# A change to a kernel

A Trainium2 kernel in raw Bass. Each change is traced through the code before it is run; then its result is given, and at the end why.

## The inputs

From the reference program:

~~~python
kernel_name = 'mk_sandwich_d1_jaxref_r8_afa092'
_drawn_inputs = setup_inputs
def setup_inputs(seed: int=0):
    np.random.seed(seed)
    _w = jnp.asarray
    def _L0_attn_setup():
        import jax, jax.numpy as jnp
        import numpy as np
        B, S, E, H = (4, 512, 128, 16)
        D = E // H
        def _phi(x):
            return jax.nn.elu(x) + 1.0
        key = jax.random.key(seed)
        k1, k2, k3 = jax.random.split(key, 3)
        x = jax.random.normal(k1, (B, S, E), dtype=jnp.float32)
        W_qkv = jax.random.normal(k2, (E, 3 * E), dtype=jnp.float32) * E ** (-0.5)
        b_qkv = jnp.zeros((3 * E,), dtype=jnp.float32)
        W_proj = jax.random.normal(k3, (E, E), dtype=jnp.float32) * E ** (-0.5)
        b_proj = jnp.zeros((E,), dtype=jnp.float32)
        return {'x': x, 'W_qkv': W_qkv, 'b_qkv': b_qkv, 'W_proj': W_proj, 'b_proj': b_proj}
    _L0_attn_in = _L0_attn_setup()
    def _L0_ffn_setup():
        import jax, jax.numpy as jnp
        import numpy as np
        EPS = 1e-05
        LN_EPS = 1e-05
        NUM_EXPERTS = 8
        TOP_K = 2
        HIDDEN = 128
        INTER = 256
        def _swiglu(x, wg, wu, wd):
            return jax.nn.silu(x @ wg) * (x @ wu) @ wd
        key = jax.random.key(seed)
        ks = jax.random.split(key, 10)
        B, S, H, I, E = (8, 512, HIDDEN, INTER, NUM_EXPERTS)
        std_h = 1.0 / np.sqrt(H)
        std_i = 1.0 / np.sqrt(I)
        return {'x': jax.random.normal(ks[0], (B, S, H), dtype=jnp.float32), 'ln_scale': jnp.ones((H,), dtype=jnp.float32), 'ln_bias': jnp.zeros((H,), dtype=jnp.float32), 'gate_w': jax.random.normal(ks[1], (E, H), dtype=jnp.float32) * 0.01, 'Wg': jax.random.normal(ks[2], (E, H, I), dtype=jnp.float32) * std_h, 'Wu': jax.random.normal(ks[3], (E, H, I), dtype=jnp.float32) * std_h, 'Wd': jax.random.normal(ks[4], (E, I, H), dtype=jnp.float32) * std_i, 'sWg': jax.random.normal(ks[5], (H, I), dtype=jnp.float32) * std_h, 'sWu': jax.random.normal(ks[6], (H, I), dtype=jnp.float32) * std_h, 'sWd': jax.random.normal(ks[7], (I, H), dtype=jnp.float32) * std_i}
    _L0_ffn_in = _L0_ffn_setup()
    _d = {'L0_attn_x': _L0_attn_in['x'], 'L0_attn_W_qkv': _L0_attn_in['W_qkv'], 'L0_attn_b_qkv': _L0_attn_in['b_qkv'], 'L0_attn_W_proj': _L0_attn_in['W_proj'], 'L0_attn_b_proj': _L0_attn_in['b_proj'], 'L0_ffn_ln_scale': _L0_ffn_in['ln_scale'], 'L0_ffn_ln_bias': _L0_ffn_in['ln_bias'], 'L0_ffn_gate_w': _L0_ffn_in['gate_w'], 'L0_ffn_Wg': _L0_ffn_in['Wg'], 'L0_ffn_Wu': _L0_ffn_in['Wu'], 'L0_ffn_Wd': _L0_ffn_in['Wd'], 'L0_ffn_sWg': _L0_ffn_in['sWg'], 'L0_ffn_sWu': _L0_ffn_in['sWu'], 'L0_ffn_sWd': _L0_ffn_in['sWd']}
    _x0 = _d['L0_attn_x']
    _d['L0_attn_x'] = jax.random.normal(jax.random.fold_in(jax.random.key(seed), 1), (8, 1024, 128), dtype=_x0.dtype)
    del _x0
    return _d
def setup_inputs(seed=0):
    import zlib
    import numpy as np
    out = dict(_drawn_inputs(seed))
    spreads = {'L0_attn_b_qkv': (0.0, 0.1),
     'L0_attn_b_proj': (0.0, 0.1),
     'L0_ffn_ln_scale': (1.0, 0.2),
     'L0_ffn_ln_bias': (0.0, 0.1)}
    factors = {}
    for name, (base, spread) in spreads.items():
        noise = np.random.default_rng([zlib.crc32(name.encode()), seed]).standard_normal(out[name].shape)
        drawn = base * np.exp(spread * noise) if base else spread * noise
        out[name] = jnp.asarray(drawn.astype(out[name].dtype))
    for name, factor in factors.items():
        out[name] = (out[name] * factor).astype(out[name].dtype)
    return out
~~~

## The kernel

This version passes the check below. Parts that the changes do not touch are left out, as marked.

~~~python
import concourse.bass as bass
from concourse import mybir
from contextlib import ExitStack
import itertools
import math
P = 128
E = 128
B, S = 8, 1024
NT = S // P
HEADS, D = 16, 8
INTER = 256
IC = INTER // P
NE = 8
TOK = B * S
# ... lines 15 to 17 left out
QU = 8
# ... lines 19 to 30 left out
TILES = 2
# ... lines 32 to 39 left out
L_ORDER = ("e", "e", "e", "e", "s", "s", "s", "s", "e", "e", "e", "e")
PER_STEP = len(ORDER)
PLAIN_STEP = B + 1
PLAIN = (PLAIN_STEP - MIX) * PER_STEP
# ... lines 44 to 50 stand in the diff
FIRST_DONE = N1 + NE
SECOND_DONE = 64
LN_EPS = 1e-5
EPS = 1e-5
# ... lines 55 to 82 left out
FIRST_XNORM = 4
STAGES = 7
ROWS_AT = (4, 5)
LAST_ROWS_AT = (3, 5)
# ... lines 87 to 94 stand in the diff
L_WEIGHTS_AT = (63, 64, 65, 67, 68)
Y_EVERY = 4
Y_EVERY_LAST = 8
Y_BEHIND = 3
# ... lines 99 to 118 left out
def program(nc, x, w_qkv, b_qkv, w_proj, b_proj, ln_scale, ln_bias, gate_w, wg, wu, wd, swg, swu, swd, out):
    f32, f32r, bf16, i32 = mybir.dt.float32, mybir.dt.float32r, mybir.dt.bfloat16, mybir.dt.int32
    ALU, ACT, AX = mybir.AluOpType, mybir.ActivationFunctionType, mybir.AxisListType
# ... lines 122 to 127 left out
    routed_v = routed_dram[0:2 * TOK, :].rearrange("(b p t) f -> b p (t f)", b=B, p=P)
    ctx = ExitStack()
    with ctx:
        def sb(name, shape, dt=f32):
            return ctx.enter_context(nc.sbuf_tensor(name, shape, dt))
        def pb(name):
            return ctx.enter_context(nc.psum_tensor(name, [P, 512], f32))
        def sem(name):
            return ctx.enter_context(nc.semaphore(name))
        wqkv = sb("wqkv", [P, 3 * E])
        wgu = [sb("wgu_slots", [P, NE, 2 * INTER]), sb("pair_rows", [P, NE, 2 * INTER])]
        wdn = sb("wdn", [P, NE, IC * E])
        swgu = sb("swgu", [P, 2 * INTER])
        swdn = sb("swdn", [P, IC * E])
# ... lines 142 to 161 left out
        tok2 = sb("tok2", [P, B * NT])
# ... lines 163 to 165 left out
        keep = sb("keep", [P, B, KEEP])
        gu_stage = keep[:, B - 2:B, 0:NE // 2 * 2 * INTER]
# ... lines 168 to 188 left out
        sum_r, gap_r, mean_r, var_r = (sb(f"{i}_r", [P, 2 * NT]) for i in ("sum", "gap", "mean", "var"))
        ve_a, nt_a, r_a = (sb(f"{i}_a", [P, NT]) for i in ("ve", "nt", "r"))
# ... lines 191 to 193 left out
        ve = sb("ve", [P, 2 * NT])
        nt_ = sb("nt_", [P, 2 * NT])
# ... lines 196 to 217 left out
        xb = [wgu[0][:, WSLOTS:NE, :].rearrange("p e n -> p (e n)")[:, 0:HALF * TILES * ROW].rearrange("p (t n) -> p t n", n=ROW),
              sb("xb1", [P, HALF * TILES, ROW])]
        yb = [wgu[1][:, 2 * i:2 * i + 2, :].rearrange("p e n -> p (e n)").rearrange("p (t n) -> p t n", n=E) for i in range(YB)]
# ... lines 221 to 251 left out
        own_f = sb("own_f", [P, GROUPS])
        own_i = sb("own_i", [P, GROUPS], i32)
        before_i = sb("before_i", [P, GROUPS], i32)
        unit_pack = sb("unit_pack", [P, GROUPS], i32)
        unit_ef = sb("unit_ef", [P, TABLE])
        unit_w = sb("unit_w", [P, TABLE], i32)
# ... lines 258 to 264 stand in the diff
        bank_p = [pb("bank_p0"), pb("bank_p1")]
        bank_g = [pb("bank_g0"), pb("bank_g1")]
        bank_h = [pb("bank_h0"), pb("bank_h1")]
        ring = [bank_g[0], bank_h[0], bank_g[1], bank_h[1]]
        gate_banks, up_banks = [bank_g[0], bank_p[0]], [bank_h[0], bank_p[1]]
        row_banks, y_banks = [bank_g[1], bank_t[0]], [bank_h[1], bank_t[1]]
        alone_row_banks, alone_y_banks = [bank_g[1], bank_p[0]], [bank_h[1], bank_p[1]]
        w_loaded, sw_loaded, ew_loaded = sem("w_loaded"), sem("sw_loaded"), sem("ew_loaded")
# ... lines 273 to 278 left out
        setup = sem("setup")
        setup_ps = sem("setup_ps")
        zero_rows, bias_set, xn_dve = sem("zero_rows"), sem("bias_set"), sem("xn_dve")
        attn_ps, xnT_ps, q_ps, kv_ps, sum_ps = sem("attn_ps"), sem("xnT_ps"), sem("q_ps"), sem("kv_ps"), sem("sum_ps")
        uT_ps, logit_ps, rank_ps = sem("uT_ps"), sem("logit_ps"), sem("rank_ps")
        gate_ps, up_ps, y_ps, xbT_ps = sem("gate_ps"), sem("up_ps"), sem("y_ps"), sem("xbT_ps")
        sgate_ps, sup_ps, sy_ps = sem("sgate_ps"), sem("sup_ps"), sem("sy_ps")
        xnT_sb, q_exp, kv_exp, uT_sb, r_done = sem("xnT_sb"), sem("q_exp"), sem("kv_exp"), sem("uT_sb"), sem("r_done")
# ... lines 287 to 293 stand in the diff
        u_dve, u_act, xn_act = sem("u_dve"), sem("u_act"), sem("xn_act")
        logit_read, rank_read = sem("logit_read"), sem("rank_read")
        dve = sem("dve")
        sp_passed = sem("sp_passed")
        dve_passed, pool_passed = sem("dve_passed"), sem("pool_passed")
# ... lines 299 to 304 left out
        res_ready = sem("res_ready")
# ... lines 306 to 308 left out
        y_out = [[sem(f"y_out{i}_{t}") for t in range(TILES)] for i in range(YB)]
# ... lines 310 to 318 left out
        def w_unit(i):
            return wgu[0][:, i % WSLOTS, :]
# ... lines 321 to 338 left out
                return y_banks[0]
            return (y_banks if n >= PLAIN_UNIT else alone_y_banks)[n % 2]
        def sy_bank(m, half):
            return alone_y_banks[half] if m == B - 1 else y_banks[0]
# ... lines 343 to 348 stand in the diff
        def order(j):
            return ORDER if j + MIX < B else L_ORDER
        def slot_of(n):
            if n >= PLAIN_UNIT:
                return PLAIN + n - PLAIN_UNIT
            j, i = divmod(n, QU)
            return j * PER_STEP + [at for at, what in enumerate(order(j)) if what == "e"][i]
        def slots_of(step):
            j, shared, unit = step - MIX, 0, (step - MIX) * QU
            for i, what in enumerate(order(j) if step < PLAIN_STEP else ("e",) * QU):
# ... lines 359 to 367 left out
        def has(b):
            return 0 <= b < B
        block = ctx.enter_context(nc.Block())
        @block.sync
        def _(sp):
# ... lines 373 to 384 left out
            sp.dma_start(swgu[:, 0:INTER], swg).then_inc(sw_loaded, 16)
            sp.dma_start(swgu[:, INTER:2 * INTER], swu).then_inc(sw_loaded, 16)
            sp.dma_start(swdn[:, :].rearrange("p (c n) -> p c n", c=IC), swd.rearrange("(c p) n -> p c n", p=P)).then_inc(sw_loaded, 16)
            load_x(2)
            load_x(3)
            for h in range(2):
                e = slice(h * NE // 2, (h + 1) * NE // 2)
                stage = gu_stage[:, h, :].rearrange("p (e n) -> p e n", e=NE // 2)
                sp.dma_start(stage[:, :, 0:INTER], wg[e, :, :].rearrange("e p n -> p e n")).then_inc(ew_loaded, 16)
                sp.dma_start(stage[:, :, INTER:2 * INTER], wu[e, :, :].rearrange("e p n -> p e n")).then_inc(ew_loaded, 16)
            for e in range(NE):
                sp.dma_start(wdn[:, e, :].rearrange("p (c n) -> p c n", c=IC), wd[e, :, :].rearrange("(c p) n -> p c n", p=P)).then_inc(ew_loaded, 16)
            sp.wait_ge(ew_loaded, 16 * (4 + NE))
# ... lines 398 to 404 left out
            for b in range(4, B):
                if b == 4:
                    sp.wait_ge(spare_in, 16)
                if b == B - 2:
# ... lines 409 to 425 left out
                if b >= SLOTS_C:
                    sp.wait_ge(pair_read, b - SLOTS_C + 1)
                sp.dma_start(pair(b).rearrange("p t c n -> p (t c n)"), routed_v[b, :, :]).then_inc(pair_in[b % SLOTS_C], 16)
            def load_last_pair():
                sp.wait_ge(pair_read, B - SLOTS_C)
                for done, at in ((pair_in[(B - 1) % SLOTS_C], slice(0, NT * E)), (pair_in_2, slice(NT * E, 2 * NT * E))):
                    sp.dma_start(pair(B - 1).rearrange("p t c n -> p (t c n)")[:, at], routed_v[B - 1, :, at]).then_inc(done, 16)
            def store(b):
                sp.wait_ge(res_ready, b + 1)
                sp.dma_start(out_v[b, :, :], kept(b, 0, NT * E)).then_inc(stored, 16)
            def store_last():
                mid = NT // 2 * E
                for i, (a, z) in enumerate(((0, mid), (mid, 2 * mid))):
                    sp.wait_ge(res_ready, B + i)
                    sp.dma_start(out_v[B - 1, :, a:z], kept(B - 1, a, z)).then_inc(stored, 16)
            def rows_landed(batches):
# ... lines 442 to 454 left out
            for n in range(UNITS):
# ... lines 456 to 464 left out
                for half in range(2):
                    if j < LISTS and i == (ROWS_AT if j < LISTS - 1 else LAST_ROWS_AT)[half]:
# ... lines 467 to 470 left out
                        rows_landed(min(j + 3, B))
                        for at in range(half * HALF, half * HALF + HALF):
                            load_unit((j + 1) * QU + at)
# ... lines 474 to 479 left out
                if n in C_LOAD_AT:
                    load_pair(C_LOAD_AT.index(n))
            y_landed(SECOND_DONE)
            for b in range(SUMMED, B - 1):
                load_pair(b)
            y_landed(UNITS)
            load_last_pair()
            for b in range(B - 1):
                store(b)
            store_last()
            sp.wait_ge(stored, 16 * (B + 1))
        @block.gpsimd
        def _(pool):
            g = nc.gpsimd
            n = [0]
            def link(ins):
                n[0] += 1
                ins.then_inc(setup, 1)
            link(g.memset(ident[:, :], 0.0))
            link(g.memset(ones[:, :], 1.0))
            link(g.memset(ones_bf[:, :], 1.0))
            link(g.memset(tri[:, :], 1.0))
            link(g.memset(head_mask[:, :], 1.0))
            link(g.memset(lower[:, :, :], 1.0))
            link(g.memset(took[:, 0:1], 0.0))
            link(g.memset(done[:, :], 0.0))
            link(g.memset(ends[:, 0:1], 0.0))
            link(g.memset(starts[:, :], float(NE * ((1 << SHIFT) + CAP))))
            for i in range(2):
                link(g.memset(u_row[i][:, :, E + 4:ROW], 0.0))
            link(g.memset(v1[:, :, E:E + 1], 1.0))
            link(g.memset(total[:, :], 0.0))
            link(g.memset(total_bf[:, :], 0.0))
            link(g.iota(rank_of[:, :], [[-1, NE]], base=NE, channel_multiplier=0, allow_small_or_imprecise_dtypes=True))
            for e in range(NE):
                link(g.memset(region[:, e:e + 1], float(e * CAP)))
            for e in range(NE):
                link(g.memset(expert_key[:, e:e + 1], float(e * ((1 << SHIFT) + CAP))))
            link(g.iota(first_row[:, :], [[W, N2]], base=0, channel_multiplier=0, allow_small_or_imprecise_dtypes=True))
            for i in range(QU):
                link(g.memset(powers[:, i:i + 1], float(NE ** i)))
            link(g.memset(unit_e[:, 0:2], 0.0))
            link(g.iota(tok2[:, :].rearrange("p (b t) -> p b t", b=B), [[2 * S, B], [2, NT]], base=0, channel_multiplier=2 * NT, allow_small_or_imprecise_dtypes=True))
            link(g.iota(unit_no[:, :], [[1, TABLE]], base=0, channel_multiplier=0, allow_small_or_imprecise_dtypes=True))
            pool.wait_ge(setup, n[0])
            link(g.affine_select(out=ident[:, :], in_=ident[:, :], compare_op=ALU.not_equal, fill=1.0, base=0, pattern=[[-1, P]], channel_multiplier=1))
            link(g.affine_select(out=tri[:, :], in_=tri[:, :], compare_op=ALU.is_gt, fill=0.0, base=0, pattern=[[1, P]], channel_multiplier=-1))
            link(g.affine_select(out=lower[:, :, :], in_=lower[:, :, :], compare_op=ALU.is_ge, fill=0.0, base=0, pattern=[[1, SEG], [-1, SEG]], channel_multiplier=0))
            link(g.affine_select(out=head_mask[:, :], in_=head_mask[:, :], compare_op=ALU.is_ge, fill=0.0, base=0, pattern=[[-D, HEADS]], channel_multiplier=1))
            pool.wait_ge(setup, n[0])
            g.affine_select(out=head_mask[:, :], in_=head_mask[:, :], compare_op=ALU.is_ge, fill=0.0, base=D - 1, pattern=[[D, HEADS]], channel_multiplier=-1).then_inc(consts, 1)
            pool.wait_ge(zero_rows, 2)
            link(g.iota(spare_rows[:, :, E:E + 1], [[2, TILES * NE], [0, 1]], base=2 * TOK + 2 * NE * W, channel_multiplier=2 * TILES * NE, allow_small_or_imprecise_dtypes=True))
# ... lines 533 to 544 stand in the diff
                t, c = divmod(i, 2)
                at = k * 2 * NT + i
                if at >= LANES:
                    pool.wait_ge(lane_out[i % LANES], 16 * (at // LANES))
                g.indirect_dma_start(slots_dram, bass.IndirectOffsetOnAxis(ap=slot_i[k % 2][:, c * NT + t:c * NT + t + 1], axis=0),
                                     u_row[k % 2][:, t, :], None).then_inc(lane_out[i % LANES], 16)
            def scatter_y(n):
# ... lines 552 to 554 left out
                for t in range(TILES):
                    pool.wait_ge(y_sb, TILES * n + t + 1)
                    at = TILES * k + t
                    g.indirect_dma_start(routed_dram, bass.IndirectOffsetOnAxis(ap=yi[:, h % (2 * YB), at:at + 1], axis=0), yb[h % YB][:, at, :], None).then_inc(y_out[h % YB][t], 16)
# ... lines 559 to 571 left out
        def _(pe):
# ... lines 573 to 591 left out
            def transpose_xn(f, halves=range(2)):
                pe.wait_ge(xn_act, of(f, 1, 1))
                for i in halves:
# ... lines 595 to 645 left out
            def shared(m, par, stage, tiles=range(4)):
# ... lines 647 to 670 left out
                if stage in (4, 6):
                    if first:
                        pe.wait_ge(centred, 1)
                    pe.wait_ge(shid_sb, of(m, 4, 2 * half + 2))
                    for t in tiles:
                        for c in range(IC):
                            last = mm(ring[k % 4][:, t * P:(t + 1) * P], hid_s[:, half, c, t * P:(t + 1) * P], swdn[:, c * E:(c + 1) * E], start=c == 0, stop=c == IC - 1)
# ... lines 678 to 693 left out
            def ranks(m):
# ... lines 695 to 697 left out
                mm(o, ones_bf[:, 0:P], total_bf[:, :].unsqueeze(1).to_broadcast([P, NT + 1, NE]), start=True, stop=False)
# ... lines 699 to 729 left out
            def group_experts():
                at = {i: 3 * (i if i >= 0 else QU + 2 + i) for i in range(-2, QU)}
                number = pe.snap(pack_reg, min_val=0, max_val=(1 << 3 * (QU + 2)) - 1)
                return {i: ((number >> at[i]) & (NE - 1)).with_bounds(min_val=0, max_val=NE - 1) for i in at}
# ... lines 734 to 740 left out
            def gate_up(k, n):
# ... lines 742 to 744 left out
                for bank, which, ready, read in ((gate_bank(k), 0, gate_ps, silu), (up_bank(k), 1, up_ps, hid_sb)):
                    if k % PER_STEP == 0 and f < B:
# ... lines 747 to 749 left out
                    for c in range(IC):
# ... lines 751 to 758 left out
            def y_bank_read(bank, done, count):
                if bank.name in read_of:
                    pe.wait_ge(*read_of[bank.name])
                read_of[bank.name] = done, count
            def down(n, e):
# ... lines 764 to 766 left out
                for t in range(TILES):
                    for c in range(IC):
                        last = mm(y_bank(n)[:, t * E:(t + 1) * E], hid[:, k % RING, c * W + t * P:c * W + (t + 1) * P],
                                  wdn[:, ds(e, 1), c * E:(c + 1) * E].rearrange("p e n -> p (e n)"), start=c == 0, stop=c == IC - 1)
                last.then_inc(y_ps, 1)
            def shared_down(k, m, half):
                pe.wait_ge(hid_sb, k + 1)
                y_bank_read(sy_bank(m, half), sy_sb, 2 * m + half + 1)
                for t in range(4):
                    for c in range(IC):
                        last = mm(sy_bank(m, half)[:, t * E:(t + 1) * E], hid[:, (k - 1 + c) % RING, t * P:(t + 1) * P], swdn[:, c * E:(c + 1) * E], start=c == 0, stop=c == IC - 1)
                last.then_inc(sy_ps, 1)
            def mixed(s):
# ... lines 780 to 782 left out
                slots = list(slots_of(s))
                kv, heads, rows = itertools.count(), itertools.count(first - DOWN_AFTER), itertools.count(first)
                if not has(s):
                    pe.wait_ge(att_sb, 4 * B)
                for what in HEAD:
                    if what == "d" and first:
                        n = next(heads)
                        down(n, e[n - first])
                    if what == "k" and has(s):
                        i = next(kv)
                        keys_values(s, range(i, i + 1))
                    if what == "x":
                        transpose_x(next(rows))
# ... lines 796 to 801 left out
                for i, (k, n, piece) in enumerate(slots):
# ... lines 803 to 837 left out
            for _ in range(WARM):
# ... lines 839 to 843 left out
            pe.wait_ge(sw_loaded, 16 * 3)
# ... lines 845 to 848 left out
            pe.wait_ge(centred, 2)
            for s in range(MIX, PLAIN_STEP):
                mixed(s)
            pe.wait_ge(att_sb, 4 * B)
            pe.wait_ge(uT_sb, 2 * B)
            pe.wait_ge(rank_read, B)
# ... lines 855 to 874 left out
            def sum_routed(b):
                for h in range(2):
                    mm(sum_banks(b)[h][:, :], ident[:, :], kept(b, (NT + 4 * h) * E, (NT + 4 * h + 4) * E), start=True, stop=False)
                for h in range(2):
                    if b == B - 1 and h:
# ... lines 880 to 885 left out
            pe.wait_ge(sy_sb, 2 * B)
            for b in range(SUMMED, B):
                sum_routed(b)
        @block.scalar
        def _(act):
            A = nc.scalar.activation
            def xnT_of(f, halves=range(2)):
                for i in halves:
# ... lines 894 to 974 left out
            for rows in (spare_rows, pad_rows[:, :, :]):
                A(rows.rearrange("p e n -> p (e n)"), minus1[:, 0:1].to_broadcast([P, n_zero]), ACT.Copy, scale=0.0).then_inc(zero_rows, 1)
# ... lines 977 to 983 left out
            def y_of(n):
# ... lines 985 to 989 left out
                for t in range(TILES):
                    at = TILES * k + t
                    A(yb[h % YB][:, at, :], y_bank(n)[:, t * E:(t + 1) * E], ACT.Copy, scale=yw[:, h % (2 * YB), at:at + 1]).then_inc(y_sb, 1)
# ... lines 993 to 995 left out
            def mixed(s):
                m, first = s - 1, (s - MIX) * QU
                slots = list(slots_of(s))
# ... lines 999 to 1002 left out
                kv, heads, rows = itertools.count(), itertools.count(first - DOWN_AFTER), itertools.count(first)
                for what in HEAD:
                    if what == "d" and first:
                        y_of(next(heads))
                    if what == "k" and has(s):
                        i = next(kv)
                        exps_kv(s, range(i, i + 1))
                    if what == "x":
                        x_of(next(rows))
                def down_read(i):
                    _, n_, piece_ = slots[i]
# ... lines 1014 to 1017 left out
                for i, (k, n, piece) in enumerate(slots):
# ... lines 1019 to 1042 left out
            def c_norm(g):
                first, batches = C_GROUPS[g]
                act.wait_ge(rc_ready, g + 1)
                for b in range(first, first + batches):
                    for t in range(NT):
                        y = kept(b, (NT + t) * E, (NT + t + 1) * E)
                        at = (b - first) * NT + t
                        ins = A(y, y, ACT.Copy, scale=r_c[:, g % 2, at:at + 1])
                        if t == NT - 1:
                            ins.then_inc(y_normed, 1)
                        yield
            def squares(b):
                i = b - SUMMED
                place = hid_s[:, i, :, :] if i < 2 else act_s[:, :, :]
                for h in range(2):
                    act.wait_ge(tail_ps, 2 * i + h + 1)
                    for t in range(4):
                        ins = A(place[:, h, t * E:(t + 1) * E], sum_banks(b)[h][:, t * E:(t + 1) * E], ACT.Square, accum_out=sq[:, i, 4 * h + t:4 * h + t + 1])
                ins.then_inc(sq_done, 1)
# ... lines 1062 to 1067 left out
            early_norm = {g: c_norm(g) for g in C_NORM_FROM}
# ... lines 1069 to 1078 left out
            for n in range(N1, UNITS):
                plain(n, UNITS)
                for g in early_norm:
                    if n >= C_NORM_FROM[g]:
                        for _ in range(C_NORM_STEP):
                            next(early_norm[g], None)
# ... lines 1085 to 1097 stand in the diff
            v = nc.vector
            base, n = [0], [0]
            def inc(ins):
                n[0] += 1
                ins.then_inc(dve, 1)
                return n[0]
            def wait(k=None):
                dv.wait_ge(dve, base[0] + (n[0] if k is None else k))
            def link(ins):
                inc(ins)
                wait()
            def rsqrt(dst, var, t):
                k = inc(v.tensor_scalar(dst.bitcast(i32), var.bitcast(i32), -0.5, float(0x5f3759df), ALU.mult, ALU.add))
                yield
                wait(k)
                k = inc(v.tensor_tensor(t, dst, dst, ALU.mult))
                yield
                wait(k)
                k = inc(v.tensor_tensor(t, t, var, ALU.mult))
                yield
                wait(k)
                k = inc(v.scalar_tensor_tensor(out=t, in0=t, scalar=-10.0 / 3.0, in1=t, op0=ALU.add, op1=ALU.mult))
                yield
                wait(k)
                k = inc(v.scalar_tensor_tensor(out=dst, in0=t, scalar=5.0, in1=dst, op0=ALU.add, op1=ALU.mult))
                yield
                wait(k)
                k = inc(v.tensor_tensor(t, dst, dst, ALU.mult))
                yield
                wait(k)
                k = inc(v.scalar_tensor_tensor(out=t, in0=t, scalar=-0.5 * THIRD ** 3, in1=var, op0=ALU.mult, op1=ALU.mult))
                yield
                wait(k)
                k = inc(v.scalar_tensor_tensor(out=dst, in0=t, scalar=1.5 * THIRD, in1=dst, op0=ALU.add, op1=ALU.mult))
                yield
                wait(k)
# ... lines 1134 to 1139 left out
            def moments(st, mean2, sums, gap, var, eps, k):
                wait(k)
                inc(v.scalar_tensor_tensor(out=sums, in0=st[:, :, 2], scalar=eps, in1=st[:, :, 5], op0=ALU.add, op1=ALU.add))
                k = inc(v.tensor_tensor(gap, st[:, :, 1], st[:, :, 4], ALU.subtract))
# ... lines 1144 to 1149 left out
                k = inc(v.scalar_tensor_tensor(out=var, in0=sums, scalar=1.0 / E, in1=gap, op0=ALU.mult, op1=ALU.add))
# ... lines 1151 to 1153 left out
            link(v.memset(bias_acc[:, :], 0.0))
            link(v.memset(bias_bf[:, :], 0.0))
            rest = 1e-6 / 32
            for p in range(0, P, 32):
                mantissa, power = math.frexp(rest)
                part = math.ldexp(round(mantissa * 256) / 256, power)
                inc(v.memset(eps_z[p:p + 32, :, :], part))
                rest -= part
            wait()
            def weights_setup():
# ... lines 1164 to 1169 left out
                for i in range(3):
# ... lines 1171 to 1176 left out
                    if i < 2:
                        c = inc(v.tensor_tensor(bias3[0:3, :], bias3[0:3, :], bias_part[0:3, :], ALU.subtract))
# ... lines 1179 to 1185 left out
            def phi(f):
# ... lines 1187 to 1198 left out
                v.tensor_tensor(kvm[:, 0:E].rearrange("p (h m) -> p h m", m=D), bank_t[0][:, 0:E].rearrange("p (h m) -> p h m", m=D),
                                head_mask[:, :].unsqueeze(2).to_broadcast([P, HEADS, D]), ALU.mult)
# ... lines 1201 to 1206 left out
            def products(m, par):
                for half in range(2):
                    for c in range(2):
                        count = of(m, 4, 2 * half + c + 1)
                        dv.wait_ge(ssilu, count)
                        dv.wait_ge(sup_ps, count)
# ... lines 1213 to 1216 left out
            def attention(f):
                for i in range(4):
# ... lines 1219 to 1223 left out
                    for h in range(2):
                        last = v.tensor_tensor(att[:, 2 * i + h, :].rearrange("p (h m) -> p h m", m=D), a[:, h, 0:E].rearrange("p (h m) -> p h m", m=D),
                                               zr[:, i % 2, h, :].unsqueeze(2).to_broadcast([P, HEADS, D]), ALU.mult)
# ... lines 1227 to 1229 left out
            def residual(k, par):
# ... lines 1231 to 1240 left out
                yield from tile_stats(lambda t: x1[:, t, :], lambda t: st_r[par][:, t, :])
            def x_stats(g, par):
                dv.wait_ge(x_loaded[par], (g - par) * 8 + 16)
                dv.sem_inc(dve_passed, 1)
                yield from tile_stats(lambda t: kept(g, t * E, (t + 1) * E), lambda t: st_r[par][:, NT + t, :])
                yield
            def norms(k, g, par):
                a, z = (0 if k is not None else NT), (2 * NT if g is not None else NT)
                yield from moments(st_r[par][:, a:z, :], mean_r[:, a:z], sum_r[:, a:z], gap_r[:, a:z], var_r[:, a:z], 0.0, n[0])
                c = inc(v.tensor_scalar(ve_r[:, NT + a:NT + z], var_r[:, a:z], LN_EPS, None, ALU.add))
                if k is not None:
                    c = inc(v.tensor_scalar(ve_r[:, 0:NT], var_r[:, 0:NT], 1.0 + LN_EPS, LN_EPS * LN_EPS, ALU.mult, ALU.add))
                yield
                wait(c)
                at = slice(a if k is not None else NT + a, NT + z)
                yield from rsqrt(r_r[par][:, at], ve_r[:, at], nt_r[:, at])
# ... lines 1257 to 1278 left out
            def att_norm(f):
                k = yield from tile_stats(lambda t: att[:, t, :], lambda t: st_a[:, t, :])
                yield from moments(st_a[:, :, :], mean_a[:, :], sum_a[:, :], gap_a[:, :], ve_a[:, :], E * LN_EPS, k)
                yield from rsqrt(r_a[:, :], ve_a[:, :], nt_a[:, :])
            def bc(a):
                return a.unsqueeze(2).to_broadcast([P, NT, NE])
            def per_e(a):
                return a.unsqueeze(1).to_broadcast([P, NT, NE])
            total_at, cnt_at = [0], [0]
            def router(m, par):
# ... lines 1289 to 1295 left out
                c = inc(v.tensor_reduce(m1[:, :], lg[:, :, :], AX.X, ALU.max))
# ... lines 1297 to 1304 left out
                c = inc(v.tensor_reduce(u_row[par][:, :, E + 1], cand[:, :, :], AX.X, ALU.max))
# ... lines 1306 to 1313 left out
                c = inc(v.tensor_reduce(m2[:, :], lg2[:, :, :], AX.X, ALU.max))
                yield
                wait(c)
                v.tensor_tensor(r_in[:, :, 0:NE], lg[:, :, :], bc(m1[:, :]), ALU.subtract)
                v.tensor_tensor(r_in[:, :, NE], m2[:, :], m1[:, :], ALU.subtract).then_inc(r_ready, 1)
# ... lines 1319 to 1325 left out
                c = inc(v.tensor_reduce(i2[:, :], cand[:, :, :], AX.X, ALU.max))
# ... lines 1327 to 1334 left out
                total_at[0] = inc(v.tensor_reduce(total_new[:, :], oh_bf[:, :, :].rearrange("p t e -> p e t"), AX.X, ALU.add))
                yield
            def weights(m, par):
                dv.wait_ge(r_done, of(m, 1, 1))
                c = inc(v.tensor_reduce(esum[:, :], r_exp[:, :, 0:NE], AX.X, ALU.add))
# ... lines 1340 to 1352 left out
            def slots(m, par):
                dv.wait_ge(rank_ps, of(m, 1, 1))
                wait(total_at[0])
                if m == B - 2:
# ... lines 1357 to 1368 left out
                inc(v.tensor_reduce(slot_f[:, 0:NT], oh1[:, :, :], AX.X, ALU.add))
                c = inc(v.tensor_reduce(slot_f[:, NT:2 * NT], oh2[:, :, :], AX.X, ALU.add))
# ... lines 1371 to 1374 left out
            def main(s, par):
                if has(s - 1):
                    yield from residual(s - 1, 1 - par)
                    yield from norms(s - 1, s + 1 if has(s + 1) else None, 1 - par)
                    yield from u_rows(s - 1, 1 - par)
                if has(s):
                    yield from attention(s)
                    yield from att_norm(s)
            def x_first(g, par):
                yield from x_stats(g, par)
                yield from norms(None, g, par)
                if g == 1:
                    yield from x_stats(g + 1, 1 - par)
            def nothing():
                return iter(())
            def numbers(a, z):
                groups, at = slice(a // QU, z // QU), slice(a, z)
                u = slice(2 + a, 2 + z)
                inc(v.tensor_scalar(unit_row[:, at], pk_i[:, at], (1 << SHIFT) - 1, None, ALU.bitwise_and))
                c = inc(v.tensor_scalar(unit_w[:, at], pk_i[:, at], SHIFT, None, ALU.arith_shift_right))
                yield
                wait(c)
                inc(v.tensor_scalar(unit_ef[:, at], unit_w[:, at], -1.0, float(NE), ALU.mult, ALU.add))
                inc(v.tensor_scalar(unit_ei[:, at], unit_w[:, at], float(NE - 1), None, ALU.min))
                c = inc(v.tensor_scalar(unit_e[:, u], unit_w[:, at], float(NE - 1), None, ALU.min))
# ... lines 1400 to 1402 left out
                c = inc(v.tensor_tensor(own_terms[:, groups, :], unit_e[:, u].rearrange("p (g u) -> p g u", u=QU), powers[:, :].unsqueeze(1).to_broadcast([P, n_g, QU]), ALU.mult))
                yield
                wait(c)
                inc(v.tensor_reduce(own_f[:, groups], own_terms[:, groups, :], AX.X, ALU.add))
                before = unit_e[:, at].rearrange("p (g u) -> p g u", u=QU)
# ... lines 1408 to 1416 left out
            def chosen(n, units):
                c = inc(v.tensor_tensor(terms[:, 0:n, 0:n], lower[:, 0:n, 0:n], length[:, 0:n].unsqueeze(1).to_broadcast([P, n, n]), ALU.mult))
                yield
                wait(c)
                c = inc(v.tensor_reduce(ends[:, 1:1 + n], terms[:, 0:n, 0:n], AX.X, ALU.add))
                yield
                wait(c)
                count = min(units, N2)
                p = past[:, 0:count * n].rearrange("p (u e) -> p u e", e=n)
                c1 = inc(v.scalar_tensor_tensor(out=key[:, 0:n + 1], in0=ends[:, 0:n + 1], scalar=float(-W), in1=starts[:, 0:n + 1], op0=ALU.mult, op1=ALU.add))
                c2 = inc(v.tensor_scalar(took[:, 1:1 + n], ends[:, 1:1 + n], float(units), None, ALU.min))
                c = inc(v.tensor_tensor(p, unit_no[:, 0:count].unsqueeze(2).to_broadcast([P, count, n]),
                                        ends[:, 1:1 + n].unsqueeze(1).to_broadcast([P, count, n]), ALU.is_ge))
                yield
                wait(c2)
                inc(v.tensor_tensor(took_of[:, 0:n], took[:, 1:1 + n], took[:, 0:n], ALU.subtract))
                c1 = inc(v.tensor_tensor(gain_seg[:, 0:n], key[:, 1:1 + n], key[:, 0:n], ALU.subtract))
                yield
                wait(c1)
                c = inc(v.tensor_tensor(p, p, gain_seg[:, 0:n].unsqueeze(1).to_broadcast([P, count, n]), ALU.mult))
                yield
                wait(c)
            def table(j):
# ... lines 1440 to 1453 left out
                if n > NE:
# ... lines 1455 to 1457 left out
                    inc(v.tensor_tensor(length[:, NE:2 * NE], tl[:, 0:NE], to[:, 0:NE], ALU.subtract))
# ... lines 1459 to 1462 left out
                c = inc(v.tensor_tensor(length[:, 0:NE], to[:, 0:NE] if n > NE else tl[:, 0:NE], done[:, :], ALU.subtract))
                yield
                wait(c)
                yield from chosen(n, QU)
                p = past[:, 0:QU * n].rearrange("p (u e) -> p u e", e=n)
                at = slice(j * QU, (j + 1) * QU)
                for a in range(0, n, NE):
# ... lines 1470 to 1472 left out
                    c = inc(v.tensor_reduce(pk_sum[:, at], p, AX.X, ALU.add))
# ... lines 1474 to 1476 left out
                c = inc(v.scalar_tensor_tensor(out=pk_i[:, at], in0=first_row[:, 0:QU], scalar=key[:, 0:1], in1=pk_sum[:, at], op0=ALU.add, op1=ALU.add))
                yield
                wait(c)
                yield from numbers(j * QU, (j + 1) * QU)
            def last_table():
# ... lines 1482 to 1502 left out
                inc(v.tensor_tensor(length[:, 0:NE], to[:, 0:NE], done[:, :], ALU.subtract))
                c = inc(v.tensor_tensor(length[:, NE:SEG], to[:, NE:SEG], to[:, 0:2 * NE], ALU.subtract))
                yield
                wait(c)
                yield from chosen(SEG, N2)
                c = inc(v.tensor_reduce(pk_sum[:, N1:TABLE], past[:, :].rearrange("p (u e) -> p u e", e=SEG), AX.X, ALU.add))
# ... lines 1509 to 1513 left out
                yield from numbers(N1, TABLE)
            phi_1 = phi(1)
            def step(s, par):
# ... lines 1517 to 1524 left out
                if s == 0:
                    for _ in side[0][0]:
                        for _ in range(FIRST_XNORM):
                            next(side[1][0], None)
                for i, _ in enumerate(main(s, par)):
                    if s == 0 and i in PHI_NEXT_AT:
                        next(phi_1)
                    for strand, at in side:
                        if i in at:
                            next(strand, None)
                    yield i
                for strand, _ in side:
                    for _ in strand:
                        pass
            def hiddens(s):
                for k, _, _ in slots_of(s):
                    hidden(k)
                    yield
            def both_tails(s):
                for h in range(2):
                    yield from tails((s - MIX) * 2 + h)
            def mixed(s, par):
                early = s < B
# ... lines 1548 to 1557 left out
                for i in range(M_SPINE if early else L_SPINE):
                    next(spine, None)
                    for strand, at in side:
                        if i in at:
                            next(strand, None)
                for strand in (spine, *(strand for strand, _ in side)):
                    assert next(strand, side) is side
            for _ in x_first(0, 0):
                pass
            dv.wait_ge(norm_done, 1)
            for t in range(NT // 2, NT):
                last = v.tensor_scalar(xn[:, t, 0:E], kept(0, t * E, (t + 1) * E), r_r[0][:, 2 * NT + t:2 * NT + t + 1], nb_r[0][:, NT + t:NT + t + 1], ALU.mult, ALU.add)
# ... lines 1570 to 1587 stand in the diff
                for k in range(half * HALF, (half + 1) * HALF):
                    if j * QU + k < UNITS:
                        dv.wait_ge(xb_in[k], j * 16 + 16)
                if h >= 2 * YB:
                    for done_ in y_out[h % YB]:
                        dv.wait_ge(done_, 16 * HALF * (h // YB - 1))
                own = unit_ef[:, h * HALF:(h + 1) * HALF].unsqueeze(2).to_broadcast([P, HALF, TILES])
# ... lines 1595 to 1606 left out
            def unit(n):
                if n % HALF == 0:
                    for _ in tails(n // HALF):
# ... lines 1610 to 1625 left out
            def c_var(var, st):
                z = NT * (st.shape[1] // NT)
                sums, gap = sum_r[:, 0:z], gap_r[:, 0:z]
                wait(c_last[0])
                inc(v.scalar_tensor_tensor(out=sums, in0=st[:, :, 2], scalar=E * LN_EPS, in1=st[:, :, 5], op0=ALU.add, op1=ALU.add))
                c = inc(v.tensor_tensor(gap, st[:, :, 1], st[:, :, 4], ALU.subtract))
# ... lines 1632 to 1636 left out
                c = inc(v.scalar_tensor_tensor(out=var, in0=sums, scalar=1.0 / E, in1=gap, op0=ALU.mult, op1=ALU.add))
                yield
                wait(c)
            def c_scale(g):
                n_t = C_GROUPS[g][1] * NT
                yield from c_var(ve[:, 0:n_t], st_of[g % 2][:, 0:n_t, :])
                if g >= 2:
                    dv.wait_ge(y_normed, C_GROUPS[g - 1][0])
                yield from rsqrt(r_c[:, g % 2, 0:n_t], ve[:, 0:n_t], nt_[:, 0:n_t])
                dv.sem_inc(rc_ready, 1)
            def c_out(b, r, y_of, tiles=range(NT)):
                dv.wait_ge(x1_shifted, b + 1)
                for t in tiles:
                    x1 = kept(b, t * E, (t + 1) * E)
                    ins = v.scalar_tensor_tensor(out=x1, in0=y_of(t), scalar=r[:, t:t + 1], in1=x1, op0=ALU.mult, op1=ALU.add)
                    if t < tiles[-1]:
                        if t % 2:
                            yield
                ins.then_inc(res_ready, 1)
                yield
            def c_group_out(g):
                first, batches = C_GROUPS[g]
                for b in range(first, first + batches):
                    dv.wait_ge(y_normed, b + 1)
                    dv.wait_ge(x1_shifted, b + 1)
                    v.tensor_tensor(kept(b, 0, NT * E), kept(b, 0, NT * E), kept(b, NT * E, 2 * NT * E), ALU.add).then_inc(res_ready, 1)
                    yield
            def summed(b):
                return lambda t: sum_banks(b)[t // 4][:, t % 4 * E:(t % 4 + 1) * E]
            st_of = [st_c, st_r[0]]
            c_last = [0]
            def last_stage():
                yield from c_sums(*C_GROUPS[0], st_of[0])
                for g in range(len(C_GROUPS)):
                    sums = c_sums(*C_GROUPS[g + 1], st_of[(g + 1) % 2]) if g + 1 < len(C_GROUPS) else nothing()
                    for _ in c_scale(g):
                        next(sums, None)
                        yield
                    for _ in sums:
                        yield
                yield True
# ... lines 1678 to 1699 stand in the diff
            for n_ in range(PLAIN_UNIT, N1):
                unit(n_)
                for _ in range(P_STRAND):
                    next(final, None)
            assert not any(True for _ in final)
            rest = last_stage()
            held = False
            for n_ in range(N1, UNITS):
                unit(n_)
                for _ in range(C_STRAND):
                    if n_ >= C_FROM and not held:
                        held = next(rest)
            for _ in rest:
# ... lines 1713 to 1715 left out
def kernel(**inputs):
    import numpy as _np
    import concourse.bacc as _bacc
    from concourse import mybir as _mybir
    from concourse.bass_utils import run_bass_kernel_spmd as _run
    nc = _bacc.Bacc("TRN2", target_bir_lowering=False, num_devices=1)
    arrays, args = {}, []
    for name in _INS:
        a = _np.ascontiguousarray(inputs[name])
        arrays[f"in_{name}"] = a
        args.append(nc.dram_tensor(f"in_{name}", a.shape, _mybir.dt.from_np(a.dtype), kind="ExternalInput").ap())
    args.append(nc.dram_tensor("out_dram", (B, S, E), _mybir.dt.float32, kind="ExternalOutput").ap())
# ... lines 1728 to 1730 left out
~~~

## The check

Each version is built for the chip and then run in the instruction-level simulator with its race detector on. The run must end, and the outputs must be finite and agree with the reference within bounds. A version can fail by a data race, a semaphore race, a deadlock, NaN or inf, wrong values, a read of memory that it has not written, or a refusal by the build. The simulator fills memory that was never written with NaN and refuses most reads of bytes that still belong to an earlier tile.

## Change 1, to the kernel above

~~~diff
--- before.py
+++ after.py
@@ -44,7 +44,7 @@
 PLAIN_UNIT = (PLAIN_STEP - MIX) * QU
 ALONE_UNIT = (B - MIX) * QU
 C_GROUPS = ((0, 1), (1, 2), (3, 2))
-C_OUT_AT = (2, 6)
+C_OUT_AT = 3
 X1_TILES = {2: range(0, 2), 3: range(2, 5), 4: range(5, 6), 5: range(6, 8)}
 X1_OF_SLOT = {5: range(0, 2), 6: range(2, 3), 7: range(3, 4), 8: range(4, 5), 9: range(5, 6), 10: range(6, 7), 11: range(7, 8)}
 FIRST = 5
@@ -87,8 +87,8 @@
 C_LOAD_AT = (60, 61, 62, 63, 64)
 C_FROM = 61
 C_STRAND = 3
-C_NORM_FROM = {0: 66, 1: 70}
-C_NORM_STEP = 3
+C_NORM_FROM = {0: 67}
+C_NORM_STEP = 2
 SUMMED = B - 3
 PADS_AT = (40, 41, 42, 43)
 L_EXP_SLOT = 7
@@ -258,7 +258,6 @@
         pad_f = sb("pad_f", [P, NE])
         pad_i = sb("pad_i", [P, NE], i32)
         sq = sb("sq", [P, B - SUMMED, NT])
-        block_mean = sb("block_mean", [P, (NE + 1) * IC])
         st_c = sb("st_c", [P, 2 * NT, 6])
         r_c = sb("r_c", [P, 2, 2 * NT])
         bank_t = [pb("bank_t0"), pb("bank_t1")]
@@ -287,7 +286,7 @@
         xbT_sb = sem("xbT_sb")
         ssilu, sy_sb = sem("ssilu"), sem("sy_sb")
         silu, y_sb = sem("silu"), sem("y_sb")
-        block_means, centred = sem("block_means"), sem("centred")
+        centred = sem("centred")
         x1_shifted, y_normed, rc_ready = sem("x1_shifted"), sem("y_normed"), sem("rc_ready")
         tail_ps, sq_done = sem("tail_ps"), sem("sq_done")
         norm_done = sem("norm_done")
@@ -343,6 +342,7 @@
         def kv_bank(f, i):
             return (bank_g[0], bank_h[0], bank_p[0], bank_p[1])[i] if f >= MIX else bank_p[i % 2]
         swdn_blocks = swdn[:, :].rearrange("p (c n) -> p c n", n=E)
+        halves = wgu[1][:, 0:2, :].rearrange("p a n -> p (a n)").rearrange("p (c n) -> p c n", n=E // 2)
         wdn_blocks = wdn[:, :, :].rearrange("p e (c n) -> p (e c) n", n=E)
         def sum_banks(b):
             return ((bank_g[1], bank_t[0]), (bank_g[0], bank_p[0]), (bank_h[0], bank_p[1]))[b - SUMMED]
@@ -533,12 +533,22 @@
             link(g.iota(pad_rows[:, :, E:E + 1], [[2 * P, TILES * NE], [0, 1]], base=2 * TOK, channel_multiplier=2, allow_small_or_imprecise_dtypes=True))
             pool.wait_ge(setup, n[0])
             pool.sem_inc(spares, 1)
-            def centre(blocks, means, count):
-                pool.wait_ge(block_means, count)
-                g.tensor_tensor(blocks, blocks, means.unsqueeze(2).to_broadcast(list(blocks.shape)), ALU.subtract).then_inc(centred, 1)
-            centre(swdn_blocks, block_mean[:, 0:IC], 1)
-            centre(wdn_blocks, block_mean[:, IC:], 2)
+            def centre(blocks):
+                part, width = halves[:, 0:blocks.shape[1], :], E // 2
+                link(g.tensor_tensor(part, blocks[:, :, 0:width], blocks[:, :, width:E], ALU.add))
+                while width > 1:
+                    width //= 2
+                    pool.wait_ge(setup, n[0])
+                    link(g.tensor_tensor(part[:, :, 0:width], part[:, :, 0:width], part[:, :, width:2 * width], ALU.add))
+                pool.wait_ge(setup, n[0])
+                link(g.tensor_scalar(part[:, :, 0:1], part[:, :, 0:1], 1.0 / E, None, ALU.mult))
+                pool.wait_ge(setup, n[0])
+                g.tensor_tensor(blocks, blocks, part[:, :, 0:1].to_broadcast(list(blocks.shape)), ALU.subtract).then_inc(centred, 1)
+            pool.wait_ge(sw_loaded, 16 * 3)
+            centre(swdn_blocks)
             pool.wait_ge(ew_loaded, 16 * (4 + NE))
+            pool.wait_ge(centred, 1)
+            centre(wdn_blocks)
             def scatter(k, i):
                 if i == 0:
                     pool.wait_ge(slots_ready, k + 1)
@@ -1085,13 +1095,16 @@
             for n in range(UNITS - DOWN_AFTER, UNITS):
                 y_of(n)
             act.wait_ge(hid_sb, PLAIN + UNITS - PLAIN_UNIT)
-            for g in early_norm:
-                for _ in early_norm[g]:
+            for g in range(2):
+                for _ in early_norm[g] if g in early_norm else c_norm(g):
                     pass
             squares(SUMMED)
-            for _ in c_norm(len(C_GROUPS) - 1):
+            last_norm = c_norm(2)
+            for _ in range(NT):
+                next(last_norm)
+            squares(SUMMED + 1)
+            for _ in last_norm:
                 pass
-            squares(SUMMED + 1)
             squares(SUMMED + 2)
         @block.vector
         def _(dv):
@@ -1570,18 +1583,9 @@
             last.then_inc(xn_dve, 1)
             for _ in weights_setup():
                 pass
-            def block_means_of(blocks, means):
-                wait(inc(v.tensor_reduce(means, blocks, AX.X, ALU.add)))
-                v.tensor_scalar(means, means, 1.0 / E, None, ALU.mult).then_inc(block_means, 1)
             for s in range(MIX):
                 for _ in step(s, s % 2):
                     pass
-                if s == 0:
-                    dv.wait_ge(sw_loaded, 16 * 3)
-                    block_means_of(swdn_blocks, block_mean[:, 0:IC])
-                if s == 1:
-                    dv.wait_ge(ew_loaded, 16 * (4 + NE))
-                    block_means_of(wdn_blocks, block_mean[:, IC:])
             def tails(h):
                 j, half, place = h // 2, h % 2, h % (2 * YB)
                 x_ = xb[half]
@@ -1678,22 +1682,20 @@
                 outs = itertools.chain(c_group_out(0), c_group_out(1))
                 for _ in outs:
                     yield
-                dv.wait_ge(sq_done, 2)
-                c = inc(v.tensor_scalar(ve[:, :], sq[:, 0:2, :].rearrange("p b t -> p (b t)"), 1.0 / E, LN_EPS, ALU.mult, ALU.add))
-                wait(c)
                 outs = c_group_out(2)
-                for i, _ in enumerate(rsqrt(r_c[:, 1, :], ve[:, :], nt_[:, :])):
-                    if i in C_OUT_AT:
-                        next(outs)
-                    yield
-                for i in range(2):
-                    yield from c_out(SUMMED + i, r_c[:, 1, i * NT:(i + 1) * NT], summed(SUMMED + i))
-                dv.wait_ge(sq_done, 3)
-                c = inc(v.tensor_scalar(ve[:, 0:NT], sq[:, 2, :], 1.0 / E, LN_EPS, ALU.mult, ALU.add))
-                wait(c)
-                yield from rsqrt(r_c[:, 0, 0:NT], ve[:, 0:NT], nt_[:, 0:NT])
+                for i in range(3):
+                    r, var = r_c[:, i % 2, NT:2 * NT], ve[:, i % 2 * NT:i % 2 * NT + NT]
+                    dv.wait_ge(sq_done, i + 1)
+                    c = inc(v.tensor_scalar(var, sq[:, i, :], 1.0 / E, LN_EPS, ALU.mult, ALU.add))
+                    wait(c)
+                    for at, _ in enumerate(rsqrt(r, var, nt_[:, i % 2 * NT:i % 2 * NT + NT])):
+                        if at == C_OUT_AT and 0 < i:
+                            next(outs)
+                        yield
+                    if i < 2:
+                        yield from c_out(SUMMED + i, r, summed(SUMMED + i))
                 for h in range(2):
-                    yield from c_out(B - 1, r_c[:, 0, :], summed(B - 1), range(h * NT // 2, (h + 1) * NT // 2))
+                    yield from c_out(B - 1, r_c[:, 0, NT:2 * NT], summed(B - 1), range(h * NT // 2, (h + 1) * NT // 2))
             for s in range(MIX, PLAIN_STEP):
                 mixed(s, s % 2)
             final = last_table()
~~~

### Trace

1. The hunks in order.
- Constants: `C_OUT_AT` becomes 3; `C_NORM_FROM = {0: 67}`, `C_NORM_STEP = 2`.
- `block_mean` (SBUF) and the semaphore `block_means` are removed.
- `halves` is a new view of `wgu[1][:, 0:2, :]`: 1024 fp32 per partition, as 16 blocks of 64.
- Pool: `centre` computes the block means itself, on GpSimd, with `halves` as scratch and `setup`, `sw_loaded`, `ew_loaded`, `centred` as semaphores.
- Scalar tail: groups 0 and 1 are normalised, then `squares(SUMMED)`, eight steps of `c_norm(2)`, `squares(SUMMED+1)`, the rest, `squares(SUMMED+2)`.
- Vector: the mean calculation is removed.
- Vector tail: one rsqrt per batch, with `r_c[:, i % 2, NT:2*NT]`, halves of `ve` and `nt_`.

2. Shapes of `halves`. `wgu[1]` is `[P, 8, 512]`; the slice 0:2 flattens to 1024, and `n = 64` gives c = 16. `swdn_blocks` is `[P, 2, 128]`; `wdn_blocks` is `[P, 16, 128]` (8 experts x IC 2). `halves[:, 0:2, :]` and `halves[:, 0:16, :]` both fit. The folds go 128 to 64 by the first add, then width 32, 16, 8, 4, 2, 1: `width > 1` at 64 gives 32, and at 2 gives width 1, adding `part[:,:,0:1]` and `part[:,:,1:2]`. The loop ends at width 1 and element 0 holds the sum of 128. Scaled by 1/E it is the mean. Correct.

3. Operand legality. All are SBUF, fp32, on Pool; `tensor_tensor` and `tensor_scalar` with ALU ops take SBUF there. `part[:, :, 0:1].to_broadcast([P, c, 128])` expands a last dim of 1, the form used by `minus1[:, 0:1].to_broadcast([P, n_zero])`. In-place `part[0:w] = part[0:w] + part[w:2w]` writes its own first input at the same addresses. The output and the second input do not overlap.

4. Are the folds ordered? `link` increments `setup` and `n[0]`; before each next fold `pool.wait_ge(setup, n[0])`. The first add of `centre` has no wait on the earlier Pool work, which was covered by `pool.wait_ge(setup, n[0])` before `sem_inc(spares, 1)`. The second `centre` writes `part` again while the first's subtract may be reading `part[:,:,0:1]`; `pool.wait_ge(centred, 1)` stands before it. Closed.

5. Is `setup` awaited elsewhere with an exact count? The printed lines show only Pool waiting for `setup`; `consts` and `spares` are the signals for others. New increments come after those. A `wait_ge` at a lower count is unaffected, since the additions come after all earlier linked operations in a serial chain.

6. Does anyone else hold `wgu[1][:, 0:2, :]` while the scratch is used? `wgu[1]` is named `pair_rows`, and `yb[i]` lies on `wgu[1][:, 2i:2i+2, :]`, so `yb[0]` is the scratch exactly. Its first writer is `y_of` for unit 0, by ScalarE in `y_of(n)`. That needs `y_bank(n)`, so PE `down(0, ...)`. PE waits `pe.wait_ge(centred, 2)` before `for s in range(MIX, PLAIN_STEP): mixed(s)`; units begin there (`first = (s - MIX) * QU`). So `yb[0]` is written after `down`, after `centred` 2, which is the last subtract's completion, and ACT waits for `y_ps`. The order Pool, PE, ACT closes.

7. Uses of `wgu[1]` before the units. `gu_stage` is in `keep`, not in `wgu`. `xb[0]` lies in `wgu[0]`. The loads of `pair(b)` for the last stage begin only at unit 60 (`C_LOAD_AT`). Whether startup work, such as weight staging in the omitted lines 142 to 161 and 398 to 404, touches `wgu[1]` is not printed. `w_unit` uses `wgu[0]` only. No printed line gives a conflict.

8. Are `swdn` and `wdn` landed before Pool reads? `sw_loaded` counts three DMAs, 48: swg, swu, swdn; `pool.wait_ge(sw_loaded, 16 * 3)` demands the full total. `ew_loaded` counts 4 + 8 DMAs, and the wait is 16 x 12. Both are full totals, so partial increments of several DMAs cannot satisfy them early.

9. Who else reads `swdn` or `wdn` before centring? PE stage 4 waits `centred` 1 when `first`; the mixed steps wait 2. Waiting for `centred` on PE at 2 happens after the MIX steps. `centred` reaches 1 only from the first subtract and 2 from the second, and Pool waits 1 between, so no increments are mixed up.

10. Deadlock at start: does Pool's longer centring block something it must supply? Next is `scatter`, which waits `slots_ready`. Between `spares` and the scatters, Pool waits only for SP loads and for its own `setup` and `centred`. SP issues the expert-weight loads after `load_x(2)`, `load_x(3)`, whose conditions are left out. The old Pool also waited on `ew_loaded` in that place before scatter, and on DVE's `block_means`. The new wait set is smaller in printed dependencies. Does `gu_stage` loading, in `keep` of batches 6 and 7, matter? SP alone.

11. The removed DVE waits: `dv.wait_ge(sw_loaded, 48)` and `dv.wait_ge(ew_loaded, 192)`. Did DVE depend on them for anything else? In the units DVE handles `hidden`, reading PSUM and SBUF products that PE and ACT supply, so the loads are awaited there. DVE writes into `keep`: batch b, with gu_stage on batches 6 and 7, are written by SP loads of x only after `b == B - 2` waits. `residual` writes kept or x1; its batch m = s-1 is low early on. Nothing printed uses the loaded weights on DVE except `weights_setup`, before both. Bytes of wdn or swdn are not touched by DVE elsewhere. The `wait(inc(...))` inside `block_means_of` also joined DVE's own stream; was a later unwaited read relying on it? The second op incremented `block_means`, and the next `step(1)` or `step(2)` started with earlier DVE ops complete. Now `step(0)` runs into `step(1)`. Later mixed steps follow one another with no such wait between them, and before the change the wait after s == 1 was only between MIX steps. `norms` passes `n[0]` to moments, which begins `wait(k)`; `main(1)` starts with `residual`, whose inputs are of step 0's other engines, of `attention` (waited in generator lines left out) or of `att_norm`. `att_norm(0)` ends in rsqrt with `wait(k)` after its last op, so step 0's main chain drains. The side strands end in lines left out, but strands generally `yield; wait(c)`. If MIX is 2 no wait follows the second removal but the mixed loop. Closed as far as printed.

12. PE timing: Pool centring takes longer, but only `centred` waits depend on it. ACT `shared` in stage 4 is downstream. No loop: the waits of the new centring need only DMAs and Pool's own work.

13. ACT tail semaphores. `y_normed` increments per batch at t == NT-1. Old order: early groups, squares 5, group 2, squares 6, 7. New: groups 0 and 1, squares(5), batch 3's eight steps, squares(6), batch 4, squares(7). In `c_norm`, `yield` follows each activation; eight `next` calls issue t = 0..7 of batch 3 and increment. Group 1 is now made by `c_norm(1)` once, and group 0 is drained from its generator; `early_norm[g] if g in early_norm else c_norm(g)` parses as the iterable of `for`. `for g in early_norm: if n >= C_NORM_FROM[g]` handles the single key 0.

14. Deadlock of the tail. `c_norm(1)` waits `rc_ready` 2; `c_norm(2)` waits 3. DVE `c_scale(g)`: for g = 2 it waits `y_normed >= C_GROUPS[1][0] = 1`, i.e. group 0 normalised. Then `rc_ready` 3. `last_stage` runs during the units and holds at `yield True` after the sums and scales, and the rest follows. ACT's group 0 normalisation begins interleaved at n >= 67, 2 steps per unit, or at the tail. DVE, in `c_scale(2)`, waits `y_normed` 1. C_STRAND = 3 strands per unit from n = 61. If that DVE wait is issued inside the unit loop, and ACT's group 0 finishes only after `hid_sb` from later units by DVE, a cycle arises. This is the crux: old group 0 started at 66 with 3 per unit, finishing 8 steps by unit 68; new starts at 67 with 2 per unit: 8 steps finish at unit 70.

15. How many units are there? UNITS = N1 + N2-like; `FIRST_DONE = N1 + NE`, `SECOND_DONE = 64`. `C_NORM_FROM = {1: 70}` suggests UNITS exceeds 70. PLAIN_UNIT = (9 - MIX) * 8, with MIX 4, is 40. A bound: TOK*2/W with W = 256 gives 64 units plus 8 partial ones, 72 at most. UNITS is TABLE - 1 = 71, so n runs to 70 and group 0 is issued over 67, 68, 69, 70: 8 activations, by unit 70.

16. When does DVE meet the wait? Strand yields from n = 61: `c_sums` for group 0 (lines left out), then c_scale(0), whose yields are about 3 plus 8, then scale(1), then scale(2). Units 61 to 70 give 30 `next` calls. c_sums of 8 tiles at perhaps one yield per tile is ~8; c_scale(0) ~11, c_scale(1) ~11 with sums interleaved (16 tiles each). Group 1's 16 tiles of sums exceed the 11 of scale(0), so 5 more. By that count scale(2) starts after about 8+11+5+11+5 = 40, beyond 30, plus c_var ~3 before the wait. So the wait lies after the unit loop, in `for _ in rest`, where DVE has already issued every unit. Then ACT can finish group 0 freely, whatever the order. The `held` stop also means the wait sits in the remainder. A margin exists unless c_sums yields far less; with a yield per pair (4 + 11 + 11 = 26, plus 3 = 29) the wait would land at unit 70, where ACT's group 0 needs units before it in ACT's queue, of which DVE has issued nearly all (the lag is DOWN_AFTER). That case is not settled by printed lines.

17. DVE tail versus ACT. `c_group_out(0)`, `(1)` wait `y_normed` 1..3, made by ACT before `squares(5)`. i = 0: wait `sq_done` 1; ACT gives squares(5) after groups 0, 1. `squares` waits `tail_ps` 1, 2 from PE `sum_routed(5)`; PE needs pairs landed and the banks free. ACT then does batch 3, squares(6) needing `tail_ps` 4, then batch 4, squares(7). DVE at i = 1 at `at == 3` calls `next(outs)`: `y_normed >= 4`, batch 3, before squares(6) on ACT: met, as `sq_done` 2 was awaited. i = 2: `y_normed >= 5`, batch 4 before squares(7). Met. Res order: `res_ready` increments: 0, 1, 2, then at i=0 `c_out(5)` gives its increment before batches 3 and 4!

18. That bears on `store(b)`: `sp.wait_ge(res_ready, b + 1)`. New order of increments: batches 0, 1, 2; then i = 0: `c_out(5)` (increment 4); i = 1: batch 3 (5), `c_out(6)` (6); i = 2: batch 4 (7), then batch 7 halves (8, 9). SP: `store(3)` waits `res_ready >= 4`, which batch 5's `c_out` meets, so it reads `kept(3, ...)` while the DVE add for batch 3 has not run. `for b in range(B - 1): store(b)` is untouched by the diff, in natural order. In the old code: group outs 0, 1, 2, then `C_OUT_AT = (2, 6)` both batches 3 and 4 within rsqrt, before `c_out(5)`: natural order.

19. What does it do? `store(3)` at `res_ready` 4 reads `kept(3, 0, NT*E)`; DVE later writes the same bytes with `v.tensor_tensor(kept(b, 0, NT*E), ...)`. Nothing orders them: SP's DMA has no semaphore that DVE awaits. `store(4)` at 5 is met by batch 3's output, while batch 4 is written at count 7. `store(5)` at 6 is safe by then. So the DMA read of batches 3 and 4 is unordered with DVE's write: a race on SBUF, and otherwise stale values in the output. SP waits 1, 2, 3 and so on to 7, one count per store.

20. Rest of the tail. `r_c[:, 0, NT:2*NT]` at i = 0: group 2's scale uses `r_c[:, 0, 0:16]`, since g % 2 = 0 and n_t = 16. Batch 4 on ACT reads `r_c[:, 0, 8:16]` (at = 8 + t), and at i = 0 DVE overwrites `r_c[:, 0, 8:16]` by rsqrt after `sq_done` 1, whereas ACT does batch 4 after squares(6). That is a second unordered write and read: batch 4 would be scaled by batch 5's factor. `c_scale` put group 2's scales there. So batch 4 is normalised wrongly as well, even with timing aside. i = 1 uses `r_c[:, 1, 8:16]` of group 1, already consumed.

21. Weighing. Two faults, both unordered accesses: `r_c[:, 0, 8:16]` written by DVE while ACT reads it, and `kept(3)` and `kept(4)` stored before their sum. The first conflicting pair in time is at i = 0. A detector reports these two pairs, which nothing orders; without it, the values could be wrong. No hang is found, and the Pool centring closes by `centred`. The forecast is a data race.

Verdict before the run: it fails with a data race (chance of passing: 4 in 100).

### Result

The version failed with a data race.

~~~text
RaceCondition: Single-core race (core 0)
READ(r_c) without proper synchronization with prior op WRITE(r_c) which is DVE instruction #1484, but this READ is only synchronized with DVE instructions through #1472.
Prior Instruction I-11161 : DVE TensorScalarPtr wait:S[dve]>=1060 out=[dt.float32@r_c_set+8:[[32, 128], [1, 8]]] in=[dt.float32@nt__set:[[16, 128], [1, 8]], 0.5625, dt.float32@r_c_set+8:[[32, 128], [1, 8]]] op0=AluOpType.add reverse0=False op1=AluOpType.mult reverse1=False apply_transpose=False is_tensor_scalar_addr=False is_scalar_tensor_tensor=True is_tensor_tensor_scan=False negate_second_output=False  update:S[dve]++1
Current Instruction I-8414 : ACT Activation out=[dt.float32@keep_set+9248:[[16448, 128], [1, 128]]] in=[dt.float32@keep_set+9248:[[16448, 128], [1, 128]], 0, dt.float32@r_c_set+8:[[32, 128], [1, 1]], 0] func=ActivationFunctionType.Copy 
~~~

## Trying a fix

Step 20 found it: I-8414 reads column 8 for batch 4 after I-11161, the final rsqrt write at `i = 0`. Plane 1, free after `y_normed` 3, must hold factors 0 and 1. Steps 18 and 19 found the second slip: the stores must follow the new `res_ready` order.

~~~diff
--- before.py
+++ after.py
@@ -431,6 +431,6 @@
                 for done, at in ((pair_in[(B - 1) % SLOTS_C], slice(0, NT * E)), (pair_in_2, slice(NT * E, 2 * NT * E))):
                     sp.dma_start(pair(B - 1).rearrange("p t c n -> p (t c n)")[:, at], routed_v[B - 1, :, at]).then_inc(done, 16)
-            def store(b):
-                sp.wait_ge(res_ready, b + 1)
+            def store(b, count):
+                sp.wait_ge(res_ready, count)
                 sp.dma_start(out_v[b, :, :], kept(b, 0, NT * E)).then_inc(stored, 16)
             def store_last():
@@ -485,6 +485,6 @@
             y_landed(UNITS)
             load_last_pair()
-            for b in range(B - 1):
-                store(b)
+            for i, b in enumerate((0, 1, 2, SUMMED, 3, SUMMED + 1, 4)):
+                store(b, i + 1)
             store_last()
             sp.wait_ge(stored, 16 * (B + 1))
@@ -1685,5 +1685,5 @@
                 outs = c_group_out(2)
                 for i in range(3):
-                    r, var = r_c[:, i % 2, NT:2 * NT], ve[:, i % 2 * NT:i % 2 * NT + NT]
+                    r, var = r_c[:, 1 - i // 2, min(i, 1) * NT:(min(i, 1) + 1) * NT], ve[:, i % 2 * NT:i % 2 * NT + NT]
                     dv.wait_ge(sq_done, i + 1)
                     c = inc(v.tensor_scalar(var, sq[:, i, :], 1.0 / E, LN_EPS, ALU.mult, ALU.add))
~~~

Batches 5 and 6 get separate halves of plane 1, whose group 1 readers ended before `y_normed` 3. Batch 7 reuses plane 0 only after `sq_done` 3, behind every batch 4 normalisation on ScalarE. Each store now waits for its own count, 1 to 7, and `store_last` still waits for 8 and 9. The remaining risk is a fault in left-out tail lines or in the centring scratch; it looks small. Chance of passing: 88 in 100.

The patched version passed the check.

The run confirms that both mended orders pass together; it tested neither hunk alone, no message ever named the stores, and the patched version was not run on a chip. The patch cures the overlap and gives up no part of the change. The cause says that plane 1 "must hold factors 0 and 1"; a separate tensor for the tail's factors would serve as well.

## Why change 1 failed

Where one engine writes bytes that another also uses, semaphores must order the two, as the Trainium skill's architecture page states. Before the change the first tail rsqrt used row 1, and row 0 was rewritten only after `sq_done` 3, behind all of `c_norm(2)`. A count names no batch, so `b + 1` held only in natural order.

A chip is exposed too: its engines are unsynchronised, and batch 4 could take batch 5's factors.

The trace in hindsight. The forecast was right. Step 20 decided it, with the exact columns and batch; steps 18 and 19 found the second fault, the store order, which the patched version also mends, though no message showed it. Step 20 goes too far with "normalised wrongly as well, even with timing aside": the pair is unordered, so wrong values depend on timing. Step 16's strand count rested on left-out lines (`c_sums`) and stayed open; the reported tail write, emitted after the unit loop, shows that the run got past that wait. Step 16's sentence that the `held` stop "means the wait sits in the remainder" is false: `yield True` stands after `c_scale(2)`, so that wait comes before the stop, and the stop does not tell whether it falls inside the unit loop. Step 12's "only `centred` waits depend on it" is false as well: the scatters stand behind the centring in Pool's stream and so come after it too, which the passing version shows to be no deadlock. Steps 7, 10 and 11 also rested on left-out lines; the patched version keeps the Pool centring and passes, so those doubts close for the simulator only.

To carry over. When a tail calculation is moved ahead of another engine's last use of a shared buffer, list the columns each group still has to read, and check in-order counter waits such as `res_ready` against the new order of increments.
